# A change to a kernel

A Trainium2 kernel in raw Bass. Each change is traced through the code before it is run; then its result is given, and at the end why.

## The inputs

From the reference program:

~~~python
kernel_name = 'mk_adaln_attn_ffn_d1_seqx_r8_05dfe0'
~~~

The reference program's inputs, by name, type and shape:

~~~text
x: float32 [32, 128, 128]
cond_512: float32 [32, 64]
L0_cond_weight: float32 [128, 128]
L0_cond_bias: float32 [128]
L0_cond_affine_w: float32 [128, 64]
L0_cond_affine_b: float32 [128]
L0_attn_W_in: float32 [128, 128]
L0_attn_b_in: float32 [128]
L0_attn_W_out: float32 [128, 128]
L0_attn_b_out: float32 [128]
L0_attn_decay: float32 []
L0_attn_mix: float32 []
L0_cond2_k_aff_w: float32 [128, 64]
L0_cond2_k_aff_b: float32 [128]
L0_cond2_k_w: float32 [128, 128]
L0_cond2_k_b: float32 [128]
L0_cond2_o_aff_w: float32 [128, 64]
L0_cond2_o_aff_b: float32 [128]
L0_cond2_o_w: float32 [128, 128]
L0_cond2_o_b: float32 [128]
L0_ffn_gate_w: float32 [128, 8]
L0_ffn_w1: float32 [8, 128, 512]
L0_ffn_b1: float32 [8, 512]
L0_ffn_w2: float32 [8, 512, 128]
L0_ffn_b2: float32 [8, 128]
~~~

## The kernel

This version passes the check below. Parts that the changes do not touch are left out, as marked.

~~~python
from contextlib import ExitStack
import concourse.bass as bass
from concourse import mybir
F32 = mybir.dt.float32
U32 = mybir.dt.uint32
ALU = mybir.AluOpType
ACT = mybir.ActivationFunctionType
AX = mybir.AxisListType.X
P = 128
CLAMP = 256.0
EPS = 1e-8
def adaln_attn_ffn(
    nc, x, cond, cw, c_bias, c_affw, c_affb, w_in, b_in, w_out, b_out, decay, mix,
    k_affw, k_affb, k_w, k_b, o_affw, o_affb, o_w, o_b, gate_w, w1, b1, w2, b2, out,
):
    B, L, C = x.shape
    WD = cond.shape[1]
    NE, _, F = w1.shape
    H, D = 16, C // 16
    assert L == P and C == P and D == 8
    G = 4
    GT = G * L
    NG = B // G
    NO = H // 2 + 1
    WRAP = H // 2
    UW = WRAP + H
    NLO = 3
    KQ = 4
    NCH = H // KQ
    FK = F // P
    T = B * L
    CAP = T + P
    NS = (T + NE * (P - 1)) // P
    RW = 2 * C + 2
    CZ, CX, CWT, CID = 0, C, 2 * C, 2 * C + 1
    SKIP = 2 * T
    xg = x.rearrange("(g k) t c -> g t k c", k=G)
    out_rows = out.rearrange("b t c -> (b t) c")
    rows_dram = nc.dram_tensor("expert_rows", (NE * CAP + P, RW), F32, kind="Internal").ap()
    with ExitStack() as ctx:
        def sb(name, shape, dt=F32):
            return ctx.enter_context(nc.sbuf_tensor(name, shape, dt))
        def sem(name):
            return ctx.enter_context(nc.semaphore(name))
        bank = [ctx.enter_context(nc.psum_tensor(f"bank{i}", [P, 512], F32)) for i in range(6)]
        ps_e = ctx.enter_context(nc.psum_tensor("ps_e", [P, H, G, H], F32))
        ps_a, ps_b, ps_av, ps_c, ps_d, ps_l = bank
        ps_h, ps_hT = bank[0:3], bank[3:6]
        pair = ps_e[:, :, :, :].rearrange("p o k h -> p (o k h)")
# ... lines 50 to 61 left out
        affs = sb("affs", [P, 3, WD])
        affsT = sb("affsT", [WD, 3, P])
        condt = sb("condt", [B, WD])
        condT = sb("condT", [WD, B])
        vec = sb("vec", [P, 8])
        scal = sb("scal", [P, 4])
        decayt = sb("decayt", [P, L])
        mods = sb("mods", [P, 3, 2, B])
        styles, demod = mods[:, :, 0, :], mods[:, :, 1, :]
        mod_a = [sb(f"mod_a{p}", [P, 2, 2, G]) for p in range(2)]
        mod_c = [sb(f"mod_c{p}", [P, 2, G]) for p in range(2)]
        styles2 = sb("styles2", [P, 3, B])
# ... lines 74 to 82 left out
        b2s = sb("b2s", [P, NE, C])
        x_in = [sb(f"x_in{p}", [P, G, C]) for p in range(2)]
        xT = sb("xT", [P, GT])
        xm = sb("xm", [P, GT])
        yaff = sb("yaff", [P, GT])
        ypad = sb("ypad", [P, G, L + 1])
        ymix = sb("ymix", [P, GT])
# ... lines 90 to 98 left out
        U = sb("U", [P, NO, G, UW])
# ... lines 100 to 150 left out
        s_sty_ps = sem("sty_ps")
        s_sty_sb = sem("sty_sb")
        s_sq_sb = sem("sq_sb")
        s_dem_ps = sem("dem_ps")
# ... lines 155 to 157 left out
        s_setup_done = sem("setup_done")
        s_xT_ps = sem("xT_ps")
        s_xT_sb = sem("xT_sb")
        s_xm_sb = sem("xm_sb")
        s_y_ps = sem("y_ps")
        s_y_aff = sem("y_aff")
        s_y_clip = sem("y_clip")
        s_y_mix = sem("y_mix")
# ... lines 166 to 169 left out
        s_o_ps = sem("o_ps")
        s_x2_sb = sem("x2_sb")
        s_x2t_ps = sem("x2t_ps")
        s_x2tok_sb = sem("x2tok_sb")
        s_x2s_sb = sem("x2s_sb")
# ... lines 175 to 180 left out
        s_ulo_sb = sem("ulo_sb")
        s_mod_a = sem("mod_a")
        s_mod_c = sem("mod_c")
        s_e3_sb = sem("e3_sb")
# ... lines 185 to 236 left out
        s_oid_sb = sem("oid_sb")
        x_ld = [sem(f"x_ld{p}") for p in range(2)]
        scat = [sem(f"scat{p}") for p in range(2)]
        z_ld = [sem(f"z_ld{u}") for u in range(3)]
        rest_ld = [sem(f"rest_ld{u}") for u in range(3)]
        o_out = [sem(f"o_out{u}") for u in range(3)]
        def due(n):
            return not isinstance(n, int) or n > 0
        def tiles(ap):
            return ap.rearrange("p (k t) -> p k t", k=G)
        def per_batch(table):
            return table.unsqueeze(2).to_broadcast([P, G, L])
        def table_entry(kind, i, engine, most):
            return nc.values_load(tab[0:1, kind, bass.ds(i, 1)], engines=(engine,), min_val=0, max_val=most,
                                  skip_runtime_bounds_check_because="the table was cut off at its largest entries")
        def tail_of(ex, engine):
            return nc.values_load(tail_row[0:1, ex:ex + 1], engines=(engine,), min_val=ex * CAP, max_val=ex * CAP + T,
                                  skip_runtime_bounds_check_because="an expert has no more rows than there are tokens")
        def run_steps(eng, step):
            step(0, 0, True, True, False, False, False)
            step(1, 1, True, True, True, False, False)
            step(2, 0, True, True, True, True, False)
            with eng.Fori(0, (NG - 4) // 2) as i:
                step(i * 2 + 3, 1, True, True, True, True, True)
                step(i * 2 + 4, 0, True, True, True, True, True)
            step(NG - 1, 1, False, True, True, True, True)
            step(NG, 0, False, False, True, True, True)
            step(NG + 1, 1, False, False, False, True, True)
            step(NG + 2, 0, False, False, False, False, True)
        block = ctx.enter_context(nc.Block())
        @block.sync
        def _(sp):
            for j, w in enumerate((cw, w_in, w_out, k_w, o_w)):
                sp.dma_start(mats[:, j, :], w).then_inc(s_mats_ld, 16)
            for j, v in enumerate((c_affb, k_affb, o_affb, c_bias, b_in, b_out, k_b, o_b)):
                sp.dma_start(vec[:, j:j + 1], v.rearrange("(p a) -> p a", a=1)).then_inc(s_vec_ld, 16)
            sp.dma_start(x_in[1][:, :, :], xg[1]).then_inc(x_ld[1], 16)
            sp.dma_start(gatew[:, :], gate_w).then_inc(s_gate_ld, 16)
            sp.wait_ge(s_vec_ld, 128)
            sp.wait_ge(s_scal_ld, 32)
            sp.wait_ge(x_ld[1], 16)
            sp.dma_start(w1s[:, :, :], w1.rearrange("e c f -> c e f")).then_inc(s_exp_ld, 16)
            sp.dma_start(w2s[:, :, :, :], w2.rearrange("e (k p) c -> p e k c", p=P)).then_inc(s_exp_ld, 16)
            sp.dma_start(b1s[:, :, :], b1.rearrange("(a e) f -> a e f", a=1).to_broadcast([P, NE, F])).then_inc(s_exp_ld, 16)
            sp.dma_start(b2s[:, :, :], b2.rearrange("(a e) f -> a e f", a=1).to_broadcast([P, NE, C])).then_inc(s_exp_ld, 16)
            with sp.Fori(0, (NG - 2) // 2) as i:
                for p in range(2):
                    sp.wait_ge(s_xT_ps, i * 2 + (1 + p))
                    sp.dma_start(x_in[p][:, :, :], xg[bass.ds(i * 2 + (2 + p), 1)].rearrange("a t k c -> (a t) k c")).then_inc(x_ld[p], 16)
            sp.wait_ge(s_consts, 1)
            sp.dma_start(rows_dram[NE * CAP:NE * CAP + P, :], tail[:, :]).then_inc(s_zero_done, 16)
            sp.wait_ge(s_tail_row, 1)
            for ex in range(0, NE, 2):
                r = tail_of(ex, mybir.EngineType.SP)
                sp.dma_start(rows_dram[bass.ds(r, P), :], tail[:, :]).then_inc(s_tails_done, 16)
            sp.wait_ge(s_tab_sb, 1)
            sp.wait_ge(s_zero_done, 16)
            sp.wait_ge(s_tails_done, 16 * NE)
            for p in range(2):
                sp.wait_ge(scat[p], 16 * G * (NG // 2))
            def load_z(q, u, first=False):
                i = q * 3 + u
                r = table_entry(1, i, mybir.EngineType.SP, NE * CAP)
                if not first:
                    sp.wait_ge(s_zt2_ps, i - 2)
                sp.dma_start(zin[u][:, :], rows_dram[bass.ds(r, P), CZ:CZ + C]).then_inc(z_ld[u], 16)
            def load_rest(q, u, first=False):
                i = q * 3 + u
                r = table_entry(1, i, mybir.EngineType.SP, NE * CAP)
                if not first:
                    sp.wait_ge(s_orow_sb, i - 2)
                sp.dma_start(rest[u][:, :], rows_dram[bass.ds(r, P), CX:RW]).then_inc(rest_ld[u], 16)
            for u in range(3):
                load_z(0, u, True)
            for u in range(3):
                load_rest(0, u, True)
            load_z(1, 0)
            load_z(1, 1)
            with sp.Fori(1, NS // 3 - 1) as q:
                for u in range(3):
                    load_z(*((q, 2) if u == 0 else (q + 1, u - 1)))
                    load_rest(q, u)
            q = NS // 3 - 1
            load_z(q, 2)
            for u in range(3):
                load_rest(q, u)
        @block.gpsimd
        def _(gp):
            gp.memset(tail[:, :], 0.0).then_inc(s_selz, 1)
            gp.memset(ident[:, :], 0.0).then_inc(s_selz, 1)
            gp.memset(ones[:, :], 1.0).then_inc(s_selz, 1)
            gp.wait_ge(s_selz, 3)
            gp.memset(tail[:, CID:CID + 1], float(SKIP))
            gp.affine_select(out=ident[:, :], in_=ident[:, :], compare_op=ALU.not_equal, fill=1.0, base=0,
                             pattern=[[-1, P]], channel_multiplier=1)
            gp.affine_select(out=lower[:, :], in_=ones[:, :], compare_op=ALU.is_gt, fill=0.0, base=0,
                             pattern=[[1, P]], channel_multiplier=-1)
            gp.iota(iota_e[:, :, :], pattern=[[0, G], [1, NE]], base=0, channel_multiplier=0, allow_small_or_imprecise_dtypes=True)
            gp.iota(ecap[:, :], pattern=[[CAP, NE]], base=0, channel_multiplier=0, allow_small_or_imprecise_dtypes=True)
            gp.iota(iota_k[:, :, :], pattern=[[0, NE], [P, B]], base=0, channel_multiplier=0, allow_small_or_imprecise_dtypes=True)
            gp.iota(iota_i[:, :, :], pattern=[[1, NS], [0, NE]], base=0, channel_multiplier=0, allow_small_or_imprecise_dtypes=True)
            gp.memset(ypad[:, :, 0:1], 0.0)
            gp.memset(onehot[:, G:G + 1, :], 0.0)
            gp.iota(tokid[:, :], pattern=[[L, B]], base=0, channel_multiplier=1, allow_small_or_imprecise_dtypes=True)
            gp.drain().then_inc(s_consts, 1)
            gp.sem_inc(s_rows_free, 2)
            gp.wait_ge(s_consts, 1)
            gp.wait_ge(s_setup_done, 1)
            def products(dst, o0, o1, kx):
                n = o1 - o0
                q = bass.AP(tensor=kx, offset=0, ap=[[G * 2 * C, P], [0, n], [2 * C, G], [1, C]])
                qo = bass.AP(tensor=kx, offset=o0 * D, ap=[[G * 2 * C, P], [D, n], [2 * C, G], [1, C]])
                return gp.tensor_tensor(dst, q, qo, ALU.mult)
            def modulations(g, u):
                gp.tensor_copy(mod_a[u][:, :, :, :], mods[:, 0:2, :, bass.ds(g * G, G)]).then_inc(s_mod_a, 1)
            modulations(0, 0)
            def step(s, u, do_h, do_a, do_b, do_c, do_d):
                ga, gb, gc, gd = s, s - 1, s - 2, s - 3
                if do_h:
                    modulations(s + 1, 1 - u)
                if do_c:
                    gp.tensor_copy(mod_c[u][:, :, :], mods[:, 2, :, bass.ds(gc * G, G)]).then_inc(s_mod_c, 1)
                if do_a:
                    gp.wait_ge(s_x2_sb, ga + 1)
                    gp.tensor_tensor(tiles(x2s[:, :]), tiles(x2T[:, :]), per_batch(mod_a[u][:, 1, 0, :]), ALU.mult).then_inc(s_x2s_sb, 1)
                if do_b:
                    c = NCH - 1
                    kx = kext[1 - u]
                    gp.wait_ge(s_e3_sb, gb + 1)
                    if due(gb * NCH - 1):
                        gp.wait_ge(s_av_ps, gb * NCH - 1)
                    ec = e3[:, :, :, :].rearrange("p o k h -> p (o k h)").unsqueeze(2).to_broadcast([P, KQ * G * H, D])
                    vo = bass.AP(tensor=kx, offset=c * KQ * D, ap=[[G * 2 * C, P], [D, KQ], [2 * C, G], [1, C]])
                    gp.tensor_tensor(av[c][:, :, :].rearrange("p o (kh d) -> p (o kh) d", d=D), ec, vo, ALU.mult).then_inc(s_av3_prod, 1)
                    gp.wait_ge(s_av3_prod, gb + 1)
                    gp.tensor_tensor(av[c][:, 0:KQ // 2, :], av[c][:, 0:KQ // 2, :], av[c][:, KQ // 2:KQ, :], ALU.add).then_inc(s_av3_sb, 1)
                if do_a:
                    gp.wait_ge(s_kext_sb, ga + 1)
                    if due(ga):
                        gp.wait_ge(s_u_sb, ga)
                    products(qk[:, NLO:NO, :, :], NLO, NO, kext[u]).then_inc(s_qkhi_sb, 1)
                if do_d:
                    gp.wait_ge(s_x2_rows, gd + 1)
                    gp.wait_ge(s_z_rows, gd + 1)
                    gp.wait_ge(s_pos_sb, gd + 1)
                    gp.nop(nofuse=True)
                    for k in range(G):
                        gp.indirect_dma_start(rows_dram[:, :], bass.IndirectOffsetOnAxis(ap=pos[1 - u][:, k:k + 1], axis=0),
                                              rows[1 - u][:, k, :], None).then_inc(scat[1 - u], 16)
                    gp.wait_ge(scat[1 - u], (gd + u + 1) * (8 * G))
                    gp.nop(nofuse=True)
                    gp.sem_inc(s_rows_free, 1)
            run_steps(gp, step)
            def send(i, u, n):
                gp.wait_ge(s_orow_sb, i + 1)
                gp.wait_ge(s_oid_sb, i + 1)
                gp.nop(nofuse=True)
                gp.indirect_dma_start(out_rows, bass.IndirectOffsetOnAxis(ap=oid[u][:, 0:1], axis=0), orow[u], None,
                                      bounds_check=T - 1, oob_is_err=False).then_inc(o_out[u], 16)
            with gp.Fori(0, NS // 3) as i:
                for u in range(3):
                    send(i * 3 + u, u, i)
            for u in range(3):
                gp.wait_ge(o_out[u], 16 * (NS // 3))
        @block.tensor
        def _(pe):
            mm = nc.tensor.matmul
            def transpose4(dst, src):
                for k in range(G):
                    last = nc.tensor.transpose(dst[:, k * P:(k + 1) * P], src(k), ident[:, :])
                return last
            pe.wait_ge(s_consts, 1)
            pe.wait_ge(s_mats_ld, 80)
            transpose4(ps_a, lambda k: mats[:, k, :])
            nc.tensor.transpose(ps_b[:, 0:P], mats[:, 4, :], ident[:, :]).then_inc(s_setT_ps, 1)
            pe.wait_ge(s_aff_ld, 64)
            for j in range(3):
                nc.tensor.transpose(ps_av[0:WD, j * P:(j + 1) * P], affs[:, j, :], ident[:, :])
            nc.tensor.transpose(ps_c[0:WD, 0:B], condt[:, :], ident[0:B, 0:B]).then_inc(s_aux_ps, 1)
            pe.wait_ge(s_aux_sb, 1)
            for j in range(3):
                last = mm(ps_d[:, j * B:(j + 1) * B], affsT[:, j, :], condT[:, :], start=True, stop=True)
            last.then_inc(s_sty_ps, 1)
            pe.wait_ge(s_sq_sb, 1)
            for j in range(3):
                last = mm(ps_l[:, j * B:(j + 1) * B], sqT[:, j, :], styles2[:, j, :], start=True, stop=True)
            last.then_inc(s_dem_ps, 1)
            pe.wait_ge(s_gate_ld, 16)
            def value_sums(g, c, offsets=range(KQ)):
                if c == NCH - 1:
                    pe.wait_ge(s_av3_sb, g + 1)
                else:
                    pe.wait_ge(s_av_sb, g * (NCH - 1) + (c + 1))
                if c == 0 and due(g):
                    pe.wait_ge(s_att_sb, g)
                if c == NCH - 1:
                    offsets = [o for o in offsets if o < KQ // 2]
                for o in offsets:
                    last = mm(ps_av[:, :], ident[:, :], av[c][:, o, :], start=c == 0 and o == 0, stop=c == NCH - 2 and o == KQ - 1)
                if o == (KQ // 2 if c == NCH - 1 else KQ) - 1:
                    last.then_inc(s_av_ps, 1)
            def head_turn(g, u):
                pe.wait_ge(x_ld[u], (g - u) * 8 + 16)
                transpose4(ps_d, lambda k: x_in[u][:, k, :]).then_inc(s_xT_ps, 1)
            def head_product(g):
                pe.wait_ge(s_xm_sb, g + 1)
                mm(ps_b[:, :], matsT[:, 0, :], xm[:, :], start=True, stop=True).then_inc(s_y_ps, 1)
            def head_hidden(g):
                pe.wait_ge(s_inp_sb, g + 1)
                if due(g):
                    pe.wait_ge(s_kext_sb, g)
                mm(ps_a[:, :], matsT[:, 1, :], inp[:, :], start=True, stop=True).then_inc(s_h_ps, 1)
            head_turn(0, 0)
            head_product(0)
            head_hidden(0)
            def step(s, u, do_h, do_a, do_b, do_c, do_d):
                ga, gb, gc, gd = s, s - 1, s - 2, s - 3
                if do_c:
                    value_sums(gc, 2, range(0, 1))
                if do_a:
                    pe.wait_ge(s_st_sb, ga + 1)
                    mm(ps_b[:, :], matsT[:, 2, :], stT[:, :], start=True, stop=True).then_inc(s_o_ps, 1)
                if do_c:
                    value_sums(gc, 2, range(1, KQ // 2))
                if do_a:
                    pe.wait_ge(s_x2_sb, ga + 1)
                    transpose4(ps_a, lambda k: x2T[:, k * P:(k + 1) * P]).then_inc(s_x2t_ps, 1)
                if do_h:
                    head_turn(s + 1, 1 - u)
                if do_a:
                    pe.wait_ge(s_x2s_sb, ga + 1)
                    mm(ps_b[:, :], matsT[:, 3, :], x2s[:, :], start=True, stop=True).then_inc(s_kx_ps, 1)
                if do_c:
                    value_sums(gc, 2, range(KQ // 2, KQ))
                if do_a:
                    pe.wait_ge(s_kxT_sb, ga + 1)
                    transpose4(ps_a, lambda k: kxT[:, k * P:(k + 1) * P]).then_inc(s_kt_ps, 1)
                if do_d:
                    pe.wait_ge(s_oh_sb, gd + 1)
                    oh = onehot[:, :, :].rearrange("p k e -> p (k e)")
                    mm(ps_l[:, 64:64 + (G + 1) * NE], lower[:, :], oh, start=True, stop=False)
                    for k in range(1, G + 1):
                        last = mm(ps_l[:, 64 + k * NE:64 + (G + 1) * NE], ones[:, :], oh[:, 0:(G + 1 - k) * NE], start=False, stop=k == G)
                    last.then_inc(s_rank_ps, 1)
                if do_h:
                    head_product(s + 1)
                if do_c:
                    pe.wait_ge(s_att_sb, gc + 1)
                    if due(gc):
                        pe.wait_ge(s_z_rows, gc)
                    transpose4(ps_c, lambda k: att[:, k * P:(k + 1) * P]).then_inc(s_at_ps, 1)
                if do_b:
                    value_sums(gb, 0)
                if do_c:
                    pe.wait_ge(s_attT_sb, gc + 1)
                    mm(ps_d[:, :], matsT[:, 4, :], attT[:, :], start=True, stop=True).then_inc(s_z_ps, 1)
                if do_b:
                    value_sums(gb, 1)
                if do_c:
                    pe.wait_ge(s_zT_sb, gc + 1)
                    if due(gc):
                        pe.wait_ge(s_base_sb, gc + 1)
                    for k in range(G):
                        last = mm(ps_l[:, k * NE:(k + 1) * NE], zT[:, k * P:(k + 1) * P], gatew[:, :], start=True, stop=True)
                    last.then_inc(s_lg_ps, 1)
                    transpose4(ps_c, lambda k: zT[:, k * P:(k + 1) * P]).then_inc(s_zt_ps, 1)
                if do_b:
                    value_sums(gb, 3, range(0, 1))
                if do_h:
                    head_hidden(s + 1)
                if do_b:
                    value_sums(gb, 3, range(1, KQ // 2))
            run_steps(pe, step)
            pe.wait_ge(s_tab_sb, 1)
            pe.wait_ge(s_exp_ld, 64)
            def z_transpose(q, u):
                pe.wait_ge(z_ld[u], q * 16 + 16)
                nc.tensor.transpose(ps_z, zin[u][:, :], ident[:, :]).then_inc(s_zt2_ps, 1)
            def up(q, u, r):
                i = q * 3 + u
                pe.wait_ge(s_zt2_sb, i + 1)
                if due(i - 2):
                    pe.wait_ge(s_hb_sb, i - 2)
                mm(ps_h[u][:, :], zt[u][:, :], w1s[:, bass.ds(r, 1), :].rearrange("p a f -> p (a f)"),
                   start=True, stop=True).then_inc(s_h2_ps, 1)
            def turn(q, u):
                i = q * 3 + u
                pe.wait_ge(s_hg_sb, i + 1)
                transpose4(ps_hT[u], lambda k: hg[u][:, k * P:(k + 1) * P]).then_inc(s_hgT_ps, 1)
            def down(q, u, r):
                i = q * 3 + u
                pe.wait_ge(s_hgT_sb, i + 1)
                if due(i):
                    pe.wait_ge(s_yb_sb, i)
                for k in range(FK):
                    last = mm(ps_y, hgT[u][:, k * P:(k + 1) * P],
                              w2s[:, bass.ds(r, 1), k, :].rearrange("p a c -> p (a c)"), start=k == 0, stop=k == FK - 1)
                last.then_inc(s_y2_ps, 1)
            def expert(q, u):
                return table_entry(0, q * 3 + u, mybir.EngineType.PE, NE - 1)
            def back(q, u, n):
                return (q, u - n) if u >= n else (q - 1, u - n + 3)
            def tile_steps(q, feed=3):
                r_up = expert(q, 0)
                for u in range(3):
                    up(q, u, r_up)
                    r_down = expert(*back(q, u, 2))
                    if u < feed:
                        z_transpose(*back(q + 1, u, 2))
                    turn(*back(q, u, 1))
                    if u < 2:
                        r_up = expert(q, u + 1)
                    down(*back(q, u, 2), r_down)
            z_transpose(0, 0)
            up(0, 0, expert(0, 0))
            z_transpose(0, 1)
            up(0, 1, expert(0, 1))
            z_transpose(0, 2)
            turn(0, 0)
            up(0, 2, expert(0, 2))
            z_transpose(1, 0)
            turn(0, 1)
            down(0, 0, expert(0, 0))
            with pe.Fori(1, NS // 3 - 1) as q:
                tile_steps(q)
            q = NS // 3 - 1
            tile_steps(q, feed=2)
            turn(q, 2)
            down(q, 1, expert(q, 1))
            down(q, 2, expert(q, 2))
        @block.scalar
        def _(act):
            a = nc.scalar.activation
            for j, v in enumerate((c_affw, k_affw, o_affw)):
                act.dma_start(affs[:, j, :], v).then_inc(s_aff_ld, 16)
            act.dma_start(condt[:, :], cond).then_inc(s_aff_ld, 16)
            for j, v in enumerate((decay, mix)):
                act.dma_start(scal[:, j:j + 1], v.rearrange("(p a) -> p a", a=1).to_broadcast([P, 1])).then_inc(s_scal_ld, 16)
            act.dma_start(x_in[0][:, :, :], xg[0]).then_inc(x_ld[0], 16)
            act.preload_act_table(ACT.Sqrt)
            act.wait_ge(s_setT_ps, 1)
            a(matsT[:, 0:4, :].rearrange("p j c -> p (j c)"), ps_a[:, :], ACT.Copy)
            a(matsT[:, 4, :], ps_b[:, 0:P], ACT.Copy).then_inc(s_setT_sb, 1)
            act.wait_ge(s_aux_ps, 1)
            a(condT[:, :], ps_c[0:WD, 0:B], ACT.Copy)
            a(affsT[:, :, :].rearrange("p j c -> p (j c)"), ps_av[0:WD, 0:3 * P], ACT.Copy).then_inc(s_aux_sb, 1)
            act.wait_ge(s_sty_ps, 1)
            act.wait_ge(s_vec_ld, 128)
            for j, gain in enumerate((float(WD) ** -0.5, 1.0, 1.0)):
                last = a(styles[:, j, :], ps_d[:, j * B:(j + 1) * B], ACT.Identity, bias=vec[:, j:j + 1], scale=gain)
            last.then_inc(s_sty_sb, 1)
            act.wait_ge(s_var_sb, 1)
            a(root[:, :, :], var[:, :, :], ACT.Sqrt).then_inc(s_root_sb, 1)
            def affine4(dst, src, scales, bias):
                for k in range(G):
                    last = a(dst[:, k * P:(k + 1) * P], src[:, k * P:(k + 1) * P], ACT.Identity,
                             scale=scales[:, k:k + 1], bias=bias)
                return last
            act.preload_act_table(ACT.Exp)
            act.wait_ge(s_setup_done, 1)
            def head_copies(g, u):
                act.wait_ge(s_mod_a, g + 1)
                act.wait_ge(s_xT_ps, g + 1)
                affine4(xm, ps_d, mod_a[u][:, 0, 0, :], 0.0).then_inc(s_xm_sb, 1)
                if due(g):
                    act.wait_ge(s_x2_sb, g)
                a(xT[:, :], ps_d[:, :], ACT.Copy).then_inc(s_xT_sb, 1)
            def head_demod(g, u):
                act.wait_ge(s_y_ps, g + 1)
                affine4(yaff, ps_b, mod_a[u][:, 0, 1, :], vec[:, 3:4]).then_inc(s_y_aff, 1)
            head_copies(0, 0)
            head_demod(0, 0)
            def step(s, u, do_h, do_a, do_b, do_c, do_d):
                ga, gb, gc, gd = s, s - 1, s - 2, s - 3
                if do_a:
                    act.wait_ge(s_y_clip, ga + 1)
                    a(tiles(ymix[:, :]), ypad[:, :, 1:L + 1], ACT.Copy, scale=scal[:, 1:2]).then_inc(s_y_mix, 1)
                    act.wait_ge(s_h_ps, ga + 1)
                    a(hT[:, :], ps_a[:, :], ACT.Relu, bias=vec[:, 4:5]).then_inc(s_h_sb, 1)
                if do_d:
                    act.wait_ge(s_zt_ps, gd + 1)
                    a(rows[1 - u][:, :, CZ:CZ + C], tiles(ps_c[:, :]), ACT.Copy).then_inc(s_z_rows, 1)
                if do_b:
                    act.wait_ge(s_sclo_sb, gb + 1)
                    a(ps_e[:, 0:H // 2, :, :], sc[:, 0:H // 2, :, :], ACT.Exp, scale=float(D) ** -0.5).then_inc(s_elo_sb, 1)
                    act.wait_ge(s_sc_sb, gb + 1)
                    a(ps_e[:, H // 2:H, :, :], sc[:, H // 2:H, :, :], ACT.Exp, scale=float(D) ** -0.5).then_inc(s_e_sb, 1)
                    a(e3[:, :, :, :], sc[:, H - KQ:H, :, :], ACT.Exp, scale=float(D) ** -0.5).then_inc(s_e3_sb, 1)
                if do_a:
                    act.wait_ge(s_x2t_ps, ga + 1)
                    a(x2tok[:, bass.ds(ga * G, G), :], tiles(ps_a[:, :]), ACT.Copy).then_inc(s_x2tok_sb, 1)
                if do_a:
                    act.wait_ge(s_kx_ps, ga + 1)
                    affine4(kxT, ps_b, mod_a[u][:, 1, 1, :], vec[:, 6:7]).then_inc(s_kxT_sb, 1)
                if do_d:
                    act.wait_ge(s_ld_sb, gd + 1)
                    a(le[:, :, :], ld[:, :, :], ACT.Exp).then_inc(s_le_sb, 1)
                if do_h:
                    head_copies(s + 1, 1 - u)
                if do_a:
                    act.wait_ge(s_kt_ps, ga + 1)
                    for r in range(2):
                        last = a(kext[u][:, :, r * C:(r + 1) * C], tiles(ps_a[:, :]), ACT.Copy)
                    last.then_inc(s_kext_sb, 1)
                if do_h:
                    head_demod(s + 1, 1 - u)
                if do_c:
                    act.wait_ge(s_mod_c, gc + 1)
                    act.wait_ge(s_at_ps, gc + 1)
                    affine4(attT, ps_c, mod_c[u][:, 0, :], 0.0).then_inc(s_attT_sb, 1)
                    act.wait_ge(s_rows_free, gc + 1)
                    a(rows[u][:, :, CX:CX + C], x2tok[:, bass.ds(gc * G, G), :], ACT.Copy)
                    a(rows[u][:, :, CID:CID + 1], tokid[:, bass.ds(gc * G, G)].unsqueeze(2), ACT.Copy).then_inc(s_x2_rows, 1)
                    act.wait_ge(s_z_ps, gc + 1)
                    affine4(zT, ps_d, mod_c[u][:, 1, :], vec[:, 7:8]).then_inc(s_zT_sb, 1)
            run_steps(act, step)
            def z_copy(q, u):
                act.wait_ge(s_zt2_ps, q * 3 + (u + 1))
                a(zt[u][:, :], ps_z, ACT.Copy).then_inc(s_zt2_sb, 1)
            def gelu(q, u):
                act.wait_ge(s_hb_sb, q * 3 + (u + 1))
                a(hg[u], hb[u], ACT.Gelu).then_inc(s_hg_sb, 1)
            def turned(q, u):
                act.wait_ge(s_hgT_ps, q * 3 + (u + 1))
                a(hgT[u], ps_hT[u][:, :], ACT.Copy).then_inc(s_hgT_sb, 1)
            act.preload_act_table(ACT.Gelu)
            act.wait_ge(s_tail_row, 1)
            for ex in range(1, NE, 2):
                r = tail_of(ex, mybir.EngineType.Activation)
                act.dma_start(rows_dram[bass.ds(r, P), :], tail[:, :]).then_inc(s_tails_done, 16)
            z_copy(0, 0)
            z_copy(0, 1)
            gelu(0, 0)
            z_copy(0, 2)
            turned(0, 0)
            gelu(0, 1)
            z_copy(1, 0)
            turned(0, 1)
            gelu(0, 2)
            with act.Fori(1, NS // 3 - 1) as q:
                for u in range(3):
                    z_copy(*((q, u + 1) if u < 2 else (q + 1, 0)))
                    turned(*((q, u - 1) if u else (q - 1, 2)))
                    gelu(q, u)
            q = NS // 3 - 1
            for u in range(3):
                if u < 2:
                    z_copy(q, u + 1)
                turned(*((q, u - 1) if u else (q - 1, 2)))
                gelu(q, u)
            turned(q, 2)
        @block.vector
        def _(dve):
            v = nc.vector
            tt, ts = v.tensor_tensor, v.tensor_scalar
            chain = [0]
            def then(ins):
                chain[0] += 1
                ins.then_inc(s_dchain, 1)
                dve.wait_ge(s_dchain, chain[0])
            dve.wait_ge(s_consts, 1)
            v.tensor_copy(base[:, :], ecap[:, :]).then_inc(s_base_sb, 1)
            dve.wait_ge(s_scal_ld, 32)
            then(ts(decayt[:, :], ones[:, :], scal[:, 0:1], None, ALU.mult))
            then(ts(scal[:, 2:3], scal[:, 1:2], -1.0, 1.0, ALU.mult, ALU.add))
            dve.wait_ge(s_setT_sb, 1)
            dve.wait_ge(s_sty_sb, 1)
            tt(styles2[:, :, :], styles, styles, ALU.mult)
            tt(sqT[:, 0, :], matsT[:, 0, :], matsT[:, 0, :], ALU.mult)
            tt(sqT[:, 1:3, :], matsT[:, 3:5, :], matsT[:, 3:5, :], ALU.mult).then_inc(s_sq_sb, 1)
            dve.wait_ge(s_dem_ps, 1)
            ts(var[:, :, :].rearrange("p j b -> p (j b)"), ps_l[:, 0:3 * B], EPS, None, ALU.add).then_inc(s_var_sb, 1)
            dve.wait_ge(s_root_sb, 1)
            then(v.reciprocal(inv[:, :, :], root[:, :, :]))
            then(tt(newt[:, :, :], inv[:, :, :], inv[:, :, :], ALU.mult))
            then(tt(newt[:, :, :], newt[:, :, :], var[:, :, :], ALU.mult))
            then(ts(newt[:, :, :], newt[:, :, :], -0.5, 1.5, ALU.mult, ALU.add))
            tt(demod, inv[:, :, :], newt[:, :, :], ALU.mult).then_inc(s_setup_done, 1)
            def shifted(o1):
                return bass.AP(tensor=U, offset=o1 * G * UW + WRAP - o1,
                               ap=[[NO * G * UW, P], [G * UW - 1, H - NO], [UW, G], [1, H]])
            def heads(ap):
                return ap.rearrange("p (k h) -> p k h", k=G)
            def step(s, u, do_h, do_a, do_b, do_c, do_d):
                ga, gb, gc, gd = s, s - 1, s - 2, s - 3
                kx = kext[1 - u]
                def value_products(c):
                    back = (3, 2, 0)[c]
                    if due(gb * NCH - back):
                        dve.wait_ge(s_av_ps, gb * NCH - back)
                    ec = ps_e[:, c * KQ:(c + 1) * KQ, :, :].rearrange("p o k h -> p (o k h)").unsqueeze(2).to_broadcast([P, KQ * G * H, D])
                    vo = bass.AP(tensor=kx, offset=c * KQ * D, ap=[[G * 2 * C, P], [D, KQ], [2 * C, G], [1, C]])
                    tt(av[c][:, :, :].rearrange("p o (kh d) -> p (o kh) d", d=D), ec, vo, ALU.mult).then_inc(s_av_sb, 1)
                if do_b:
                    dve.wait_ge(s_kext_sb, gb + 1)
                    q = bass.AP(tensor=kx, offset=0, ap=[[G * 2 * C, P], [0, NLO], [2 * C, G], [1, C]])
                    qo = bass.AP(tensor=kx, offset=0, ap=[[G * 2 * C, P], [D, NLO], [2 * C, G], [1, C]])
                    tt(qk[:, 0:NLO, :, :], q, qo, ALU.mult).then_inc(s_qk_sb, 1)
                if do_a:
                    dve.wait_ge(s_y_aff, ga + 1)
                    ts(ypad[:, :, 1:L + 1], tiles(yaff[:, :]), CLAMP, -CLAMP, ALU.min, ALU.max).then_inc(s_y_clip, 1)
                if do_b:
                    dve.wait_ge(s_qk_sb, gb + 1)
                    v.reduce_sum(U[:, 0:NLO, :, WRAP:UW], qk[:, 0:NLO, :, :].rearrange("p o k (h d) -> p (o k) h d", d=D), AX).then_inc(s_ulo_sb, 1)
                if do_a:
                    dve.wait_ge(s_y_mix, ga + 1)
                    v.scalar_tensor_tensor(tiles(inp[:, :]), ypad[:, :, 0:L], scal[:, 2:3], tiles(ymix[:, :]),
                                           ALU.mult, ALU.add).then_inc(s_inp_sb, 1)
# ... lines 745 to 751 left out
                if do_a:
                    dve.wait_ge(s_h_sb, ga + 1)
                    for k in range(G):
                        last = v.tensor_tensor_scan(stT[:, k * L:(k + 1) * L], decayt[:, :], hT[:, k * L:(k + 1) * L], 0.0,
                                                    ALU.mult, ALU.add)
                    last.then_inc(s_st_sb, 1)
                if do_d:
                    dve.wait_ge(s_lmax_sb, gd + 1)
# ... lines 760 to 773 left out
                if do_a:
                    dve.wait_ge(s_o_ps, ga + 1)
                    v.scalar_tensor_tensor(x2T[:, :], ps_b[:, :], vec[:, 5:6], xT[:, :], ALU.add, ALU.add).then_inc(s_x2_sb, 1)
                if do_b:
                    dve.wait_ge(s_m_part, gb + 1)
# ... lines 779 to 782 left out
                if do_b:
                    dve.wait_ge(s_m_sb, gb + 1)
                    if due(gb):
                        dve.wait_ge(s_e3_sb, gb)
                    m = heads(mx[:, 2, :]).unsqueeze(1)
# ... lines 788 to 844 left out
            def bias_up(q, u):
                i = q * 3 + u
                r = table_entry(0, i, mybir.EngineType.DVE, NE - 1)
                dve.wait_ge(s_h2_ps, i + 1)
                if due(i - 2):
                    dve.wait_ge(s_hg_sb, i - 2)
                tt(hb[u], ps_h[u][:, :], b1s[:, bass.ds(r, 1), :].rearrange("p a f -> p (a f)"), ALU.add).then_inc(s_hb_sb, 1)
            def finish(q, u, first):
                i = q * 3 + u
                r = table_entry(0, i, mybir.EngineType.DVE, NE - 1)
                dve.wait_ge(s_y2_ps, i + 1)
                tt(yb[u], ps_y, b2s[:, bass.ds(r, 1), :].rearrange("p a f -> p (a f)"), ALU.add).then_inc(s_yb_sb, 1)
                if not first:
                    dve.wait_ge(o_out[u], q * 16)
                dve.wait_ge(rest_ld[u], q * 16 + 16)
                v.tensor_copy(oid[u][:, :], rest[u][:, CID - C:CID - C + 1]).then_inc(s_oid_sb, 1)
                dve.wait_ge(s_yb_sb, i + 1)
                v.scalar_tensor_tensor(orow[u], yb[u], rest[u][:, CWT - C:CWT - C + 1], rest[u][:, 0:C],
                                       ALU.mult, ALU.add).then_inc(s_orow_sb, 1)
            for u in range(3):
                bias_up(0, u)
            finish(0, 0, True)
            def tile_step(q, u, first=False):
                bias_up(q, u)
                finish(*((q, 0) if u == 2 else (q - 1, u + 1)), first)
            for u in range(3):
                tile_step(1, u, u < 2)
# ... lines 872 to 877 left out
_INS = ['x', 'cond_512', 'L0_cond_weight', 'L0_cond_bias', 'L0_cond_affine_w', 'L0_cond_affine_b', 'L0_attn_W_in',
# ... lines 879 to 881 left out
def kernel(**inputs):
# ... lines 883 to 887 left out
    for name in _INS:
# ... lines 889 to 891 left out
        args.append(nc.dram_tensor(f"in_{name}_dram", a.shape, mybir.dt.from_np(a.dtype), kind="ExternalInput").ap())
    shape = tuple(inputs['x'].shape)
    args.append(nc.dram_tensor("out_0_dram", shape, mybir.dt.float32, kind="ExternalOutput").ap())
    adaln_attn_ffn(nc, *args)
    r = run_bass_kernel_spmd(nc, [arrays], core_ids=[0])
    return r.results[0]["out_0_dram"]
~~~

## The check

Each version is built for the chip and then run in the instruction-level simulator with its race detector on. The run must end, and the outputs must be finite and agree with the reference within bounds. A version can fail by a data race, a semaphore race, a deadlock, NaN or inf, wrong values, a read of memory that it has not written, or a refusal by the build. The simulator fills memory that was never written with NaN and refuses most reads of bytes that still belong to an earlier tile. The race detector takes semaphore waits and drains, with what follows from them, as order. Queue order serves between TensorE's matmuls and transposes, except in the row-tile case below; on another engine it does not order a compute instruction's write after an earlier compute instruction's read, whatever the distance. It also counts as data races, when nothing orders them, two engines on one PSUM bank and 32-partition quadrant, reads included; two matmuls from different row tiles of one tiling mode into one bank and quadrant; and two Pool instructions in which different Q7 cores both read or both write the same 16 partitions, the cores being counted from each operand's start partition. A wait on an engine's compute instruction covers its earlier compute instructions. Most reads of SBUF or PSUM bytes last written under another tensor's name are refused, padding included.

## Change 1, to the kernel above

~~~diff
--- before.py
+++ after.py
@@ -413,9 +413,11 @@
             for j in range(3):
                 nc.tensor.transpose(ps_av[0:WD, j * P:(j + 1) * P], affs[:, j, :], ident[:, :])
             nc.tensor.transpose(ps_c[0:WD, 0:B], condt[:, :], ident[0:B, 0:B]).then_inc(s_aux_ps, 1)
+            pe.wait_ge(x_ld[0], 16)
+            transpose4(ps_d, lambda k: x_in[0][:, k, :]).then_inc(s_xT_ps, 1)
             pe.wait_ge(s_aux_sb, 1)
             for j in range(3):
-                last = mm(ps_d[:, j * B:(j + 1) * B], affsT[:, j, :], condT[:, :], start=True, stop=True)
+                last = mm(ps_c[:, P + j * B:P + (j + 1) * B], affsT[:, j, :], condT[:, :], start=True, stop=True)
             last.then_inc(s_sty_ps, 1)
             pe.wait_ge(s_sq_sb, 1)
             for j in range(3):
@@ -446,7 +448,6 @@
                 if due(g):
                     pe.wait_ge(s_kext_sb, g)
                 mm(ps_a[:, :], matsT[:, 1, :], inp[:, :], start=True, stop=True).then_inc(s_h_ps, 1)
-            head_turn(0, 0)
             head_product(0)
             head_hidden(0)
             def step(s, u, do_h, do_a, do_b, do_c, do_d):
@@ -537,16 +538,16 @@
             def back(q, u, n):
                 return (q, u - n) if u >= n else (q - 1, u - n + 3)
             def tile_steps(q, feed=3):
-                r_up = expert(q, 0)
+                first = r_up = expert(q, 0)
                 for u in range(3):
                     up(q, u, r_up)
-                    r_down = expert(*back(q, u, 2))
+                    r_down = expert(*back(q, u, 2)) if u < 2 else first
                     if u < feed:
                         z_transpose(*back(q + 1, u, 2))
                     turn(*back(q, u, 1))
+                    down(*back(q, u, 2), r_down)
                     if u < 2:
                         r_up = expert(q, u + 1)
-                    down(*back(q, u, 2), r_down)
             z_transpose(0, 0)
             up(0, 0, expert(0, 0))
             z_transpose(0, 1)
@@ -574,6 +575,17 @@
                 act.dma_start(scal[:, j:j + 1], v.rearrange("(p a) -> p a", a=1).to_broadcast([P, 1])).then_inc(s_scal_ld, 16)
             act.dma_start(x_in[0][:, :, :], xg[0]).then_inc(x_ld[0], 16)
             act.preload_act_table(ACT.Sqrt)
+            def affine4(dst, src, scales, bias):
+                for k in range(G):
+                    last = a(dst[:, k * P:(k + 1) * P], src[:, k * P:(k + 1) * P], ACT.Identity,
+                             scale=scales[:, k:k + 1], bias=bias)
+                return last
+            def head_copies(g, scales):
+                act.wait_ge(s_xT_ps, g + 1)
+                affine4(xm, ps_d, scales, 0.0).then_inc(s_xm_sb, 1)
+                if due(g):
+                    act.wait_ge(s_x2_sb, g)
+                a(xT[:, :], ps_d[:, :], ACT.Copy).then_inc(s_xT_sb, 1)
             act.wait_ge(s_setT_ps, 1)
             a(matsT[:, 0:4, :].rearrange("p j c -> p (j c)"), ps_a[:, :], ACT.Copy)
             a(matsT[:, 4, :], ps_b[:, 0:P], ACT.Copy).then_inc(s_setT_sb, 1)
@@ -583,29 +595,18 @@
             act.wait_ge(s_sty_ps, 1)
             act.wait_ge(s_vec_ld, 128)
             for j, gain in enumerate((float(WD) ** -0.5, 1.0, 1.0)):
-                last = a(styles[:, j, :], ps_d[:, j * B:(j + 1) * B], ACT.Identity, bias=vec[:, j:j + 1], scale=gain)
+                last = a(styles[:, j, :], ps_c[:, P + j * B:P + (j + 1) * B], ACT.Identity, bias=vec[:, j:j + 1], scale=gain)
             last.then_inc(s_sty_sb, 1)
+            act.wait_ge(s_sty_sb, 1)
+            head_copies(0, styles[:, 0, 0:G])
             act.wait_ge(s_var_sb, 1)
             a(root[:, :, :], var[:, :, :], ACT.Sqrt).then_inc(s_root_sb, 1)
-            def affine4(dst, src, scales, bias):
-                for k in range(G):
-                    last = a(dst[:, k * P:(k + 1) * P], src[:, k * P:(k + 1) * P], ACT.Identity,
-                             scale=scales[:, k:k + 1], bias=bias)
-                return last
             act.preload_act_table(ACT.Exp)
             act.wait_ge(s_setup_done, 1)
-            def head_copies(g, u):
-                act.wait_ge(s_mod_a, g + 1)
-                act.wait_ge(s_xT_ps, g + 1)
-                affine4(xm, ps_d, mod_a[u][:, 0, 0, :], 0.0).then_inc(s_xm_sb, 1)
-                if due(g):
-                    act.wait_ge(s_x2_sb, g)
-                a(xT[:, :], ps_d[:, :], ACT.Copy).then_inc(s_xT_sb, 1)
-            def head_demod(g, u):
+            def head_demod(g, scales):
                 act.wait_ge(s_y_ps, g + 1)
-                affine4(yaff, ps_b, mod_a[u][:, 0, 1, :], vec[:, 3:4]).then_inc(s_y_aff, 1)
-            head_copies(0, 0)
-            head_demod(0, 0)
+                affine4(yaff, ps_b, scales, vec[:, 3:4]).then_inc(s_y_aff, 1)
+            head_demod(0, demod[:, 0, 0:G])
             def step(s, u, do_h, do_a, do_b, do_c, do_d):
                 ga, gb, gc, gd = s, s - 1, s - 2, s - 3
                 if do_a:
@@ -632,14 +633,15 @@
                     act.wait_ge(s_ld_sb, gd + 1)
                     a(le[:, :, :], ld[:, :, :], ACT.Exp).then_inc(s_le_sb, 1)
                 if do_h:
-                    head_copies(s + 1, 1 - u)
+                    act.wait_ge(s_mod_a, s + 2)
+                    head_copies(s + 1, mod_a[1 - u][:, 0, 0, :])
                 if do_a:
                     act.wait_ge(s_kt_ps, ga + 1)
                     for r in range(2):
                         last = a(kext[u][:, :, r * C:(r + 1) * C], tiles(ps_a[:, :]), ACT.Copy)
                     last.then_inc(s_kext_sb, 1)
                 if do_h:
-                    head_demod(s + 1, 1 - u)
+                    head_demod(s + 1, mod_a[1 - u][:, 0, 1, :])
                 if do_c:
                     act.wait_ge(s_mod_c, gc + 1)
                     act.wait_ge(s_at_ps, gc + 1)
~~~

### Trace

1. The diff, hunk by hunk.
- Hunk 1 (PE setup): adds `pe.wait_ge(x_ld[0], 16)` and the group-0 transposes into `ps_d` (incrementing `s_xT_ps`) before `s_aux_sb`; the style matmuls move from `ps_d[:, j*B:]` to `ps_c[:, P + j*B:]`.
- Hunk 2: removes `head_turn(0, 0)`, with its wait on `x_ld[0]`.
- Hunk 3 (`tile_steps`): `r_down` for u = 2 reuses `first`; the load of `r_up` moves after `down`.
- Hunk 4 (ACT): `affine4` and `head_copies` are defined earlier; `head_copies` takes `scales` and loses the wait on `s_mod_a`.
- Hunk 5 (ACT): styles are read from `ps_c`; `act.wait_ge(s_sty_sb, 1)` and `head_copies(0, styles[:, 0, 0:G])` come before the Sqrt; `head_demod(0, demod[:, 0, 0:G])`. The wait `s_mod_a >= 1` is gone for group 0.
- Hunk 6 (ACT step): `act.wait_ge(s_mod_a, s + 2)` stands before `head_copies`; scales come from `mod_a[1 - u]`.

2. The early transposes into `ps_d`. The removed wait was `(g - u) * 8 + 16` = 16 for g = u = 0, equal to the new one. `ident` is covered by `s_consts`, waited at the top of the PE block. No setup instruction now writes `ps_d` before them. The count of `s_xT_ps` is unchanged: 1 after group 0. SP reloads `x_in[0]` after `s_xT_ps >= 1`, which fires on the last transpose, and the Trainium skill (PSUM — Partial Sum Buffer) states that matmuls complete in program order. The reload is on `x_ld[0]` too: it is issued only after the transposes, which follow the wait for 16, so that wait cannot be met by it. The next write to `ps_d` is `head_turn(1, 1)` in step 0. Does it follow ACT's reads of `ps_d`? It comes after `pe.wait_ge(s_x2_sb, 1)`, which follows `s_o_ps`, `s_st_sb`, `s_h_sb`; ACT's Relu comes after both reads in `head_copies(0)`, and a wait covers earlier instructions. Ordered.

3. The style matmuls in `ps_c`. Bounds: columns P + 3B must be at most 512, so B at most 128. `condt` is `[B, WD]` in SBUF and `ident[0:B, 0:B]` is sliced from a 128-square, so B ≤ 128 and the top column is at most 128 + 384 = 512. `condT` sits in columns 0:B, below 128, so the ranges are disjoint. Same bank as ACT's read `a(condT, ps_c[0:WD, 0:B])`: that read precedes the `affsT` copy that increments `s_aux_sb`, and PE waits `s_aux_sb >= 1` before the matmuls. Each matmul is `start=True, stop=True`, nothing accumulates; clearing bits leaves the data of the earlier column ranges readable. ACT reads after `s_sty_ps >= 1`. The next write into `ps_c` is the `att` transpose in step 2, long after PE has waited on ACT increments such as `s_xm_sb >= 1`, which follows the style reads. No bank conflict remains.

4. `head_copies(0, styles[:, 0, 0:G])`. Shape [P, 4], the same values gpsimd copies into `mod_a[0][:, 0, 0, :]` from `mods[:, 0, 0, 0:4]`. The scale is an SBUF fp32 [P,1] pointer, legal for ScalarE. Same-engine read after write: `act.wait_ge(s_sty_sb, 1)` stands between the style activations and the use. `s_xT_ps >= 1` is waited inside. Concurrent accesses to `mods`: DVE reads `styles` (read with read) and writes `demod`, which is `mods[:, :, 1, :]`, other bytes in SBUF. `xm` and `xT` have no earlier readers at g = 0. Identity and Copy are fillers in every table set.

5. Deadlock check. ACT waits `s_xT_ps >= 1` before the Sqrt; PE gives it before `s_aux_sb`, needing only `x_ld[0]`, whose DMA ACT issues at its start. PE's `head_product(0)` follows the `s_dem_ps` matmuls and `s_gate_ld`; it writes `ps_b` after `s_xm_sb >= 1`, which follows ACT's `matsT` read of `ps_b`. `s_sq_sb` needs `s_sty_sb`, given before `head_copies`. No cycle forms.

6. `head_demod(0, demod[:, 0, 0:G])` reads `mods[:, 0, 1, 0:4]`, written by DVE's last setup `tt` that increments `s_setup_done`; `act.wait_ge(s_setup_done, 1)` precedes it. Values equal `mod_a[0][:, 0, 1, :]`.

7. The removed wait `s_mod_a >= 1`. Who else reads `mod_a[0]` in step 0? ACT: `affine4(kxT, ps_b, mod_a[u][:, 1, 1, :], ...)` after `s_kx_ps >= 1`, before the new `s_mod_a >= 2` wait. Gpsimd: `tensor_tensor(x2s, x2T, per_batch(mod_a[u][:, 1, 0, :]))` after `gp.wait_ge(s_x2_sb, ga + 1)`. The writer is gpsimd's `modulations(0, 0)`, incrementing `s_mod_a` to 1.

8. Gpsimd's read in step 0. The gpsimd block never waits on `s_mod_a`; between `modulations(0, 0)` and the `x2s` product stand only `modulations(1, 1)` and the wait on `s_x2_sb`. In the passing version the order came through ACT: `s_mod_a >= 1`, then `s_xm_sb`, `s_y_ps`, `s_y_aff`, `s_y_clip`, `s_y_mix`, `s_inp_sb`, `s_h_ps`, `s_h_sb`, `s_st_sb`, `s_o_ps`, `s_x2_sb` = 1. Does the new chain to `s_x2_sb` = 1 pass through any wait on gpsimd after the copy? ACT up to the Relu waits on `s_y_ps`, `s_y_clip`, `s_h_ps`, `s_setup_done`; its first `s_mod_a` wait comes after `kxT`. PE in step 0 before `s_o_ps` waits on `s_st_sb` only (do_c is false). DVE in step 0 has only do_a and do_h active; its printed waits are `s_y_aff`, `s_y_mix`, `s_h_sb`, `s_o_ps`. Its only gpsimd wait printed up to step 0 is `s_consts`, earlier than the copy. Parts of the DVE step are left out; the verdict rests on the printed lines. On these, the write of `mod_a[0]` and gpsimd's read of it have queue order only. Off TensorE the check does not count queue order between two compute instructions on the same bytes, and the Trainium skill (GPSIMD Engine Reference) states that consecutive Pool instructions are not a barrier and completion gates only what waits on the semaphore. The read after write is unordered.

9. ACT's read for `kxT` in step 0 follows `s_kx_ps` = 1, from `s_x2s_sb` = 1, an increment on a gpsimd instruction later than the copy; a wait covers earlier instructions, so this read is closed. Later steps: at step s, ACT waits `s_mod_a >= s + 2` (2, ..., NG), the same as the old g + 1, and the chain of step 8 holds for groups 1 onward. Overwrites of `mod_a` keep their earlier order; group 0 has one reader fewer.

10. `tile_steps`. For u = 2, `back(q, 2, 2)` = (q, 0), so `expert(q, 0)` equals `first`. For q = 1: u = 0 gives (0, 1), u = 1 gives (0, 2), u = 2 uses (1, 0). The value is loaded within the same iteration and `tab` is unchanged after `s_tab_sb`. One more register stays live across the body; no semaphore count changes. Moving the `r_up` load after `down` still places it before the next `up`.

11. Weighing. PSUM moves, counts and indices close. One access stays open: gpsimd's step-0 read of `mod_a[0][:, 1, 0, :]` against its own `modulations(0, 0)`, formerly ordered through the ACT wait that hunk 5 removes. It is missing on every schedule and is met in step 0. The forecast is a data race, subject to a DVE wait in the unprinted lines.

Verdict before the run: it fails with a data race (chance of passing: 27 in 100).

### Result

The version failed with a data race.

~~~text
RaceCondition: Single-core race (core 0)
READ(mod_a0) without proper synchronization with prior op WRITE(mod_a0) which is Pool instruction #19, but this READ is only synchronized with Pool instructions through #18.
Prior Instruction I-388 :  PL TensorCopy wait:S[setup_done]>=1 out=[dt.float32@mod_a0_set:[[16, 128], [1, 16]]] in=[dt.float32@mods_set:[[192, 128], [32, 4], [1, 4]]]  update:S[mod_a]++1
Current Instruction I-391 :  PL TensorTensor wait:S[x2_sb]>=1 out=[dt.float32@x2s_set:[[512, 128], [1, 512]]] in=[dt.float32@x2T_set:[[512, 128], [1, 512]], dt.float32@mod_a0_set+8:[[16, 128], [1, 4], [0, 128]]] op=AluOpType.mult  update:S[x2s_sb]++1
~~~

## Trying a fix

Steps 7 and 8 found it: Pool write #19, I-388, is `modulations(0, 0)`, and I-391 is the `x2s` product, synchronized only through #18. A wait for `s_mod_a` in ACT before `head_demod` restores the former chain and leaves the early `head_copies` alone.

~~~diff
--- before.py
+++ after.py
@@ -607,4 +607,5 @@
                 act.wait_ge(s_y_ps, g + 1)
                 affine4(yaff, ps_b, scales, vec[:, 3:4]).then_inc(s_y_aff, 1)
+            act.wait_ge(s_mod_a, 1)
             head_demod(0, demod[:, 0, 0:G])
             def step(s, u, do_h, do_a, do_b, do_c, do_d):
~~~

ACT now waits for the copy before `yaff`, so `s_y_aff`, `s_y_clip`, `s_inp_sb` and the later waits carry it to `s_x2_sb` = 1 and the Pool read. The threshold is the one the passing kernel used, with the same second increment behind it. The copy needs only `s_consts` and `s_setup_done`, so no cycle forms. A second fault in the setup moves, hidden by this one, is the remaining risk and looks small. Chance of passing: 91 in 100.

The patched version passed the check.

The run confirms the restored order in the simulator; the patched version was not run on a chip. The patch cures the fault but adds more order than needed: `yaff` now waits for a copy whose data it does not read. A wait in the gpsimd block before the `x2s` product should also serve. The forecast's "needs only `s_consts` and `s_setup_done`" is false: gpsimd first waits for `s_selz` = 3.

## Why change 1 failed

Off TensorE the check does not count queue order between two compute instructions on the same bytes. Before the change, the wait that opened `head_copies(0, 0)` carried the copy's completion to the Pool product.

Harm on a chip is unclear (not run). The Trainium skill (GPSIMD Engine Reference) names a stale read for partitions that a different core wrote. Here both operands start at partition 0 and span 128, so each core reads what it wrote.

The trace in hindsight. Step 8 decided it and holds. Two side remarks are inexact and leave the verdict unchanged. Step 9 says that group 0 has one reader fewer, but two ACT reads of `mod_a[0]` are gone (`head_copies` and `head_demod`), and ACT still reads it for `kxT`. Step 5 says that PE needs only `x_ld[0]` to give `s_xT_ps`, but PE has also waited on `s_consts`, `s_mats_ld` and `s_aff_ld` before that point. Step 8 rested on left-out lines of the DVE step; the message settles that doubt. The patched version adds one ACT wait, and its pass in the simulator agrees with what steps 2, 3, 4, 6 and 10 conclude.

To carry over. When a change removes a cross-engine wait, list the other accesses that it ordered, directly or through later waits, including later instructions on the engine that signalled it, and check whether their only order ran through the removed wait.
